# A change to a kernel

A Trainium2 kernel in raw Bass. Each change is traced through the code before it is run; then its result is given, and at the end why.

## The inputs

From the reference program:

~~~python
kernel_name = 'mk_vit_tower_d1_tok_img768_r4_f00210'
~~~

The reference program's inputs, by name, type and shape:

~~~text
x: float32 [16, 3, 64, 64]
L0_tok_W0: float32 [64, 48]
L0_tok_b0: float32 [64]
L0_tok_W1: float32 [64, 192]
L0_tok_b1: float32 [64]
L0_tok_W2: float32 [64, 768]
L0_tok_b2: float32 [64]
L0_tok_Wf: float32 [192, 192]
L0_tok_bf: float32 [192]
L0_tok_idx0: int32 [4096]
L0_tok_idx1: int32 [1024]
L0_tok_idx2: int32 [256]
L0_attn_W_attn: float32 [192, 576]
L0_attn_b_attn: float32 [576]
L0_attn_W_proj: float32 [192, 192]
L0_attn_b_proj: float32 [192]
L0_ffn_weights_in: float32 [21, 192]
L0_ffn_weights_out: float32 [21, 192]
~~~

## The kernel

This version passes the check below. Parts that the changes do not touch are left out, as marked.

~~~python
import concourse.bass as bass
from concourse import mybir
from contextlib import ExitStack
B, CH, IMG = 16, 3, 64
GP, EMB = 16, 64
D = 3 * EMB
S = IMG * IMG // GP
P = 128
TT = S // P
NT = B * TT
H, HS = 12, 16
HALF = D // 2
# ... lines 13 to 19 stand in the diff
KM = KQ + 2
G = 3
HG = H // G
SU = 9
SCALE = 0.25
class Image:
    def __init__(self, pair, off):
        self.pair, self.off = pair, off
        number = off if isinstance(pair, int) else None
        self.first, self.second, self.late, self.last = number == 0, number == 1, number == B - 2, number == B - 1
    def __add__(self, n):
        return Image(self.pair, self.off + n)
    def __sub__(self, n):
        return Image(self.pair, self.off - n)
# ... lines 34 to 40 stand in the diff
    ACT = mybir.ActivationFunctionType
    AX = mybir.AxisListType
    ctx = ExitStack()
    with ctx:
        def sb(name, shape, dt=fp32):
            return ctx.enter_context(nc.sbuf_tensor(name, shape, dt))
        def sem(name):
            return ctx.enter_context(nc.semaphore(name))
        ID = sb("ID", [P, P])
        CARRY = sb("CARRY", [1, 2])
        IDB = sb("IDB", [P, P], bf16)
        MASKQ = sb("MASKQ", [P, 4, P], bf16)
        W0S = sb("W0S", [EMB, GP * F0])
        W1S = sb("W1S", [HALF, 2, EMB])
        W2S = sb("W2S", [F2, GP, EMB])
# ... lines 56 to 63 stand in the diff
        BV = sb("BV", [P, D])
        BP = sb("BP", [P, D])
        I0 = sb("I0", [P, TT * GP], i32)
        I1 = sb("I1", [P, GP // 2], i32)
# ... lines 68 to 70 left out
        HT = sb("HT", [P, NT, D])
        ST = sb("ST", [P, NT, 6])
        MV = sb("MV", [P, NT, 2])
        VE = sb("VE", [P, NT])
        SD = sb("SD", [P, NT])
        RSTD = sb("RSTD", [P, NT])
        NMR = sb("NMR", [P, NT])
        XN = sb("XN", [P, TT, D])
        XNT = sb("XNT", [HALF, 2, S])
        PART = [sb(f"PART{i}", [HALF, 4, S], bf16) for i in range(PARTS)]
        RES = sb("RES", [HALF, 4, S])
# ... lines 82 to 85 left out
        MP = sb("MP", [P, G, TT, 2, HG], bf16)
        MT = sb("MT", [2 * HG, G, S], bf16)
        OT = sb("OT", [P, 3, S])
        RC = sb("RC", [P, TT, H])
        ON = sb("ON", [P, TT, D])
        ONT = sb("ONT", [HALF, 2, S])
# ... lines 92 to 98 stand in the diff
            G1 = tok("G1", [P, GP // 2, B * F1])
            G2 = tok("G2", [P, 2, B * F2])
            G0R = tok("G0R", [P, TT, B, GP * F0])
            G1R = tok("G1R", [P, B, HALF])
            G1T = tok("G1T", [HALF, 2, B, T1])
            G2T = tok("G2T", [F2, GP, B, T2])
            E1 = tok("E1", [EMB, B * T1])
            E2 = tok("E2", [EMB, B * T2])
# ... lines 107 to 122 stand in the diff
        g2_in, g1_in = sem("g2_in"), sem("g1_in")
        g1r_ok, g0r_ok = sem("g1r_ok"), sem("g0r_ok")
        g0_in = [sem(f"g0_in{t}") for t in range(TT)]
        pe_a, pe_d = sem("pe_a"), sem("pe_d")
        act_a, dve_d = sem("act_a"), sem("dve_d")
        va_init = sem("va_init")
        stat, var_ok, sd_ok, rstd_ok, nmr_ok = sem("stat"), sem("var_ok"), sem("sd_ok"), sem("rstd_ok"), sem("nmr_ok")
        xn_ok, xt_ps, xnt_ok, qk_ps, p0_ok, r_ok, p1_ok, p2_ok = [
            sem(n) for n in ("xn_ok", "xt_ps", "xnt_ok", "qk_ps", "p0_ok", "r_ok", "p1_ok", "p2_ok")]
        stored, stacked = [sem(f"stored_{w}") for w in "qk"], sem("stacked")
        v_ps, v_ok = sem("v_ps"), sem("v_ok")
        s_ps, max_ok, mh_ok, mp_ok, mt_ps, mt_ok = [
            sem(n) for n in ("s_ps", "max_ok", "mh_ok", "mp_ok", "mt_ps", "mt_ok")]
# ... lines 136 to 152 stand in the diff
        def _(sp):
            for t, src in ((I2, ix2), (I1, ix1), (I0, ix0)):
                sp.dma_start(t[:, :], src).then_inc(ld_idx, 16)
            sp.dma_start(ID[:, :], identf).then_inc(ld_const, 16)
            sp.dma_start(W2S[:, :, :], w2t.rearrange("(g f) e -> f g e", g=GP)).then_inc(ld_const, 16)
            sp.dma_start(W1S[:, :, :], w1t.rearrange("(g f) e -> f g e", g=2)).then_inc(ld_const, 16)
            sp.dma_start(WFS[:, :, :], wft.rearrange("(l e) o -> e l o", l=3)).then_inc(ld_const, 16)
            sp.dma_start(W0S[:, :], w0).then_inc(ld_const, 16)
            sp.dma_start(BC[:, :], bcol).then_inc(ld_const, 16)
            for t, src in ((BFB, bf), (BV, bv), (BP, bp)):
                sp.dma_start(t[:, :], src.rearrange("(a n) -> a n", a=1).broadcast_to([P, D])).then_inc(ld_const, 16)
            sp.dma_start(LH[GP * F0:P, :, :].rearrange("k (b t) n -> k b (t n)", b=B),
                         interp.rearrange("k (a n) -> k a n", a=1).broadcast_to([T2 + T1, B, S])).then_inc(ld_interp, 16)
            sp.dma_start(BQK[:, :], bqk).then_inc(ld_const, 16)
# ... lines 167 to 173 stand in the diff
            for b in range(B):
                r = (b % 8) * T2
                sp.dma_start(RH[GP * F0:GP * F0 + T2, b, :], Z2[r:r + T2, b // 8, :]).then_inc(ld_z2, 16)
            def step(b, par, has_front, has_own=True):
                def fixed(value):
                    return value if isinstance(value, int) else sp.snap(value)
                f = b + 1
                image, half, whole = fixed(f.count(1)), fixed(f.count(2, 1)), fixed(f.count(2, 2))
                in_dram = fixed(f.count(16 * PARTS, 16 * PARTS))
                in_rows = [fixed(b.count(G, g + 1)) for g in range(G)] if has_own else None
                view = parts[bass.ds(image, 1), :, :, :, :].rearrange("a n (w m) p s -> (a n) w (m p s)", w=2) if has_front else None
                def store(w, n):
                    if has_front:
                        sp.wait_ge((p0_ok, p1_ok, p2_ok)[n], half if w == 0 else whole)
                        sp.dma_start(parts[bass.ds(image, 1), n, 2 * w:2 * w + 2, :, :].rearrange("a m p s -> p (a m) s"),
                                     PART[n][:, 2 * w:2 * w + 2, :]).then_inc(stored[w], 16)
                def load(w, dst):
                    if has_front:
                        sp.wait_ge(stored[w], in_dram)
# ... lines 193 to 198 left out
                def maxima(g):
                    if has_own:
                        sp.wait_ge(mt_ok, in_rows[g])
# ... lines 202 to 222 left out
            for k in range(NT // 4):
                sp.wait_ge(o_ok, 2 * k + 2)
                sp.dma_start(out[4 * k * P:(4 * k + 4) * P, :].rearrange("(t p) d -> p t d", p=P),
                             OUTS[:, 2 * (k % 2):2 * (k % 2) + 2, :].rearrange("p a (t d) -> p (a t) d", d=D)).then_inc(out_ok[k % 2], 16)
            for n in range(2):
                sp.wait_ge(out_ok[n], 16 * (NT // 8))
        @block.gpsimd
        def _(pool):
# ... lines 231 to 239 left out
            for i in range(2):
                pool.memset(VA[i][:, :, :, HS:32], 0.0).then_inc(va_init, 1)
            pool.wait_ge(va_init, 2)
            for i in range(2):
                pool.memset(VA[i][:, :, :, HS:HS + 1], 1.0).then_inc(va_init, 1)
                pool.wait_ge(va_init, 3 + 2 * i)
# ... lines 246 to 253 stand in the diff
                                   ALU.subtract).then_inc(p2_ok, 1)
            def causal(b, g, own):
                n = 2 * g + own
                if not (b.first and n == 0):
                    pool.wait_ge(carried, b.count(6, n))
                pool.wait_ge(exp_ok, b.count(SU, 3 * g + 2 + own))
                pool.tensor_tensor(CARRY[:, 1:2], CARRY[:, 0:1], CARRY[:, 0:1], ALU.add).then_inc(carried, 1)
# ... lines 261 to 282 left out
                step(Image(i, 0), True, True)
                step(Image(i, 1), True, True)
            step(Image(0, B - 2), True, True)
# ... lines 286 to 291 stand in the diff
            job = 0
            def a_bank():
                return BANK[job % 4]
            for b in range(B):
                act.wait_ge(pe_a, job + 1)
                nc.scalar.copy(G2T[:, :, b, :], a_bank()[0:F2, 0:2 * P].rearrange("f (g t) -> f g t", t=T2)).then_inc(act_a, 1)
# ... lines 298 to 302 left out
            nc.scalar.copy(Z2[:, :, :], a_bank()[:, 0:2 * D].rearrange("p (a d) -> p a d", a=2)).then_inc(act_a, 1)
# ... lines 304 to 309 left out
            nc.scalar.copy(RH[0:GP * F0, :, :], C0[:, :].rearrange("p (a d) -> p a d", a=1).broadcast_to([GP * F0, B, D])).then_inc(act_a, 1)
# ... lines 311 to 317 left out
            act.wait_ge(var_ok, 1)
            nc.scalar.activation(SD[:, :], VE[:, :], ACT.Sqrt).then_inc(sd_ok, 1)
            def front(b):
                act.wait_ge(xt_ps, b.count(1, 1))
                nc.scalar.copy(XNT[:, :, :], BANK[MB][0:HALF, :].rearrange("p (k s) -> p k s", k=2)).then_inc(xnt_ok, 1)
            def first_part(b, w):
                act.wait_ge(qk_ps, b.count(2, w + 1))
                if not b.first:
                    act.wait_ge(stored[w], b.count(16 * PARTS))
# ... lines 327 to 330 left out
            def middle(b, w):
                act.wait_ge(r_ok, b.count(2, w + 1))
                nc.scalar.copy(PART[1][:, 2 * w:2 * w + 2, :], RES[:, 2 * w:2 * w + 2, :]).then_inc(p1_ok, 1)
            def outputs_t(b):
                act.wait_ge(t2_ps, b.count(1, 1))
                nc.scalar.copy(ONT[:, :, :], BANK[MA][0:HALF, :].rearrange("p (k s) -> p k s", k=2)).then_inc(ont_ok, 1)
            def out_group(b, late):
                if not b.first and not late:
                    act.wait_ge(t1_ps, b.count(2))
                if late:
                    act.wait_ge(av_ps, b.count(3, 3))
                    nc.scalar.copy(OT[:, 2, :], BANK[O_BANK[1]][:, 0:S]).then_inc(ot_ok, 1)
                else:
                    act.wait_ge(av_ps, b.count(3, 2))
                    nc.scalar.copy(OT[:, 0:2, :], BANK[O_BANK[0]][:, :].rearrange("p (g s) -> p g s", g=2)).then_inc(ot_ok, 1)
            def exp(b, par, v):
                act.wait_ge(st_ps, b.count(SU, v + 1))
                if not b.first and v % 3 == 0:
                    act.wait_ge(av_ps, (b - 1).count(3, v // 3 + 1))
                nc.scalar.activation(PT[:, v, :], BANK[T_BANK[(SU * par + v) % 2]][:, :], ACT.Exp, scale=SCALE).then_inc(exp_ok, 1)
            def maxima(b, g):
                act.wait_ge(mt_ps, b.count(G, g + 1))
                bank = MA if g == 0 else MB
                nc.scalar.copy(MT[:, g, :], BANK[bank][0:2 * HG, 0:S // 2].bitcast(bf16)).then_inc(mt_ok, 1)
            def step(b, par, has_ahead, has_front, has_back, has_old):
# ... lines 356 to 382 left out
                exp(b, par, 5)
# ... lines 384 to 391 left out
            with act.Fori(1, B // 2 - 1) as i:
                step(Image(i, 0), 0, True, True, True, True)
                step(Image(i, 1), 1, True, True, True, True)
# ... lines 395 to 419 stand in the diff
            job = 0
            def d_bank():
                return BANK[4 + job % 4]
            dve.wait_ge(g1_in, 16 * (GP // 2))
            nc.vector.tensor_copy(G1R[:, :, :].rearrange("p b (g f) -> p g b f", f=F1), G1[:, :, :].rearrange("p g (b f) -> p g b f", f=F1)).then_inc(g1r_ok, 1)
            for q in range(4):
                dve.wait_ge(pe_d, job + 1)
                nc.vector.tensor_copy(G1T[:, :, 4 * q:4 * q + 4, :],
                                      d_bank()[0:HALF, :].rearrange("p (b g t) -> p g b t", b=4, g=2)).then_inc(dve_d, 1)
                job += 1
            dve.wait_ge(pe_d, job + 1)
            nc.vector.tensor_tensor(CB[:, :], d_bank()[:, 0:D], BFB[:, :], ALU.add).then_inc(dve_d, 1)
# ... lines 432 to 436 left out
            for q in range(B // 2):
                dve.wait_ge(pe_d, job + 1)
                nc.vector.tensor_tensor(RH[T1:P, 2 * q:2 * q + 2, :], d_bank()[T1:P, 0:2 * D].rearrange("p (b d) -> p b d", b=2),
                                        CB[T1:P, :].rearrange("p (a d) -> p a d", a=1).broadcast_to([T1, 2, D]), ALU.add).then_inc(dve_d, 1)
                job += 1
            done = 0
            for t in range(TT):
# ... lines 444 to 446 left out
                for q in range(B // 2):
                    dve.wait_ge(pe_d, job + 1)
                    view = HT[:, :, :].rearrange("p (b t) d -> p b t d", t=TT)[:, 2 * q:2 * q + 2, t, :]
# ... lines 450 to 452 left out
                    for b in (2 * q, 2 * q + 1):
                        nc.vector.bn_stats(ST[:, TT * b + t, :], HT[:, TT * b + t, :]).then_inc(stat, 1)
                        done += 1
# ... lines 456 to 469 stand in the diff
                    dve.wait_ge(xt_ps, b.count(1))
                for t in range(TT):
                    k = b.count(TT, t)
                    ins = nc.vector.tensor_scalar(XN[:, t, :], HT[:, bass.ds(k, 1), :].rearrange("p a d -> p (a d)"),
                                                  RSTD[:, bass.ds(k, 1)], NMR[:, bass.ds(k, 1)], ALU.mult, ALU.add)
                ins.then_inc(xn_ok, 1)
            def row_max(b, par, u):
                dve.wait_ge(s_ps, b.count(SU, u + 1))
                if u % 3 == 0 and not b.first:
                    dve.wait_ge(mp_ok, (b - 1).count(G, u // 3 + 1))
                bank = BANK[S_BANK[(SU * par + u) % 2]]
                g, r = u // 3, u % 3
                if r == 0:
                    nc.vector.reduce_max(MX[:, 0, HG * g:HG * (g + 1)], bank[:, :].rearrange("p (h k) -> p h k", h=4), AX.X).then_inc(max_ok, 1)
                else:
                    nc.vector.reduce_max(MX[:, 1, HG * g + 2 * r - 2:HG * g + 2 * r], bank[:, :].rearrange("p (h k) -> p h k", h=2), AX.X).then_inc(max_ok, 1)
# ... lines 486 to 501 left out
            def normalise(b, t):
                dve.wait_ge(t1_ps, b.count(2, t + 1))
                o = BANK[T1_BANK[t]][:, 0:3 * P].rearrange("p (h c) -> p h c", h=H)
                nc.vector.reciprocal(RC[:, t, :], o[:, :, HS]).then_inc(rc_ok, 1)
                dve.wait_ge(rc_ok, b.count(2, t + 1))
                nc.vector.tensor_tensor(ON[:, t, :].rearrange("p (h c) -> p h c", h=H), o[:, :, 0:HS],
                                        RC[:, t, :].rearrange("p (h a) -> p h a", a=1).broadcast_to([P, H, HS]), ALU.mult).then_inc(on_ok, 1)
            def minus_max(b, g):
                dve.wait_ge(max_ok, b.count(SU, 3 * g + 3))
                if not b.first:
                    dve.wait_ge(mt_ps, (b - 1).count(G, g + 1))
                mx = MX[:, :, HG * g:HG * (g + 1)]
                nc.vector.tensor_scalar(MP[:, g, :, 0, :], mx, -1.0, None, ALU.mult).then_inc(mh_ok, 1)
                dve.wait_ge(mh_ok, b.count(G, g + 1))
                nc.vector.scalar_tensor_tensor(MP[:, g, :, 1, :], mx, -1.0, MP[:, g, :, 0, :], ALU.mult, ALU.subtract).then_inc(mp_ok, 1)
            def residual(b):
                dve.wait_ge(pj_ps, b.count(1, 1))
                hv = HT[:, bass.ds(b.count(TT), TT), :]
                nc.vector.tensor_tensor(H2[:, :, :], BANK[MA][:, 0:2 * D].rearrange("p (t d) -> p t d", t=2), hv, ALU.add).then_inc(h2_ok, 1)
            def residual_bias(b):
                hv = HT[:, bass.ds(b.count(TT), TT), :]
                dve.wait_ge(h2_ok, b.count(2, 1))
                nc.vector.tensor_tensor(H2[:, :, :], H2[:, :, :], BP[:, :].rearrange("p (a d) -> p a d", a=1).broadcast_to([P, 2, D]),
                                        ALU.add).then_inc(h2_ok, 1)
                dve.wait_ge(h2_ok, b.count(2, 2))
                for t in range(TT):
                    nc.vector.bn_stats(ST2[:, t, :], H2[:, t, :]).then_inc(st2_ok, 1)
                dve.wait_ge(st2_ok, b.count(2, 2))
                nc.vector.tensor_scalar(hv, H2[:, :, :], 1.0, None, ALU.mult)
                for t in range(TT):
                    nc.vector.bn_aggr(MV2[:, t, :], ST2[:, t, :]).then_inc(mv2_ok, 1)
                dve.wait_ge(mv2_ok, b.count(2, 2))
                nc.vector.tensor_scalar(MV[:, bass.ds(b.count(TT), TT), :], MV2[:, :, :], 1.0, None, ALU.mult).then_inc(mvh_ok, 1)
            def step(b, par, has_ahead, has_front, has_back, has_old):
# ... lines 536 to 549 left out
                if has_back:
                    normalise(b - 1, 0)
                    normalise(b - 1, 1)
# ... lines 553 to 560 left out
                if has_old:
                    residual_bias(b - 2)
            dve.wait_ge(nmr_ok, 1)
            norm(Image(0, 0))
            rest(Image(0, 0), 0)
# ... lines 566 to 571 stand in the diff
                step(Image(i, 0), 0, True, True, True, True)
# ... lines 573 to 628 stand in the diff
            ja, jd = 0, 0
            def a_bank():
                if ja >= 4:
                    pe.wait_ge(act_a, ja - 3 + (1 if ja >= 20 + 4 else 0))
                return BANK[ja % 4]
            def d_bank():
                if jd >= 4:
                    pe.wait_ge(dve_d, jd - 3)
                return BANK[4 + jd % 4]
            pe.wait_ge(g2_in, 32)
            for b in range(B):
                bank = a_bank()
                for g in range(2):
                    ins = nc.tensor.transpose(bank[0:F2, g * P:(g + 1) * P], G2[:, g, b * F2:(b + 1) * F2], ID[:, :])
# ... lines 643 to 664 left out
            nc.tensor.matmul(d_bank()[:, 0:D], BC[:, 0:1].broadcast_to([EMB, P]), WFS[:, 0, :], start=True, stop=True).then_inc(pe_d, 1)
# ... lines 666 to 717 left out
            def qk(b, w):
                pe.wait_ge(xnt_ok, b.count(1, 1))
                if w == 0 and not (b.first or b.second):
                    pe.wait_ge(mt_ok, (b - 2).count(G, G))
# ... lines 722 to 728 left out
            def v_proj(b):
                if b.first:
                    pe.wait_ge(r_ok, 2)
                else:
                    pe.wait_ge(mt_ok, (b - 1).count(G, 2))
# ... lines 734 to 738 left out
            def scores(b, par, u):
                n = SU * par + u
                if b.first:
                    if u >= 2:
                        pe.wait_ge(max_ok, u - 1)
                else:
                    pe.wait_ge(max_ok, b.count(SU, u - 1))
                bank = BANK[S_BANK[n % 2]]
                g, r = u // 3, u % 3
                if r == 0:
# ... lines 749 to 751 left out
                    nc.tensor.matmul(bank[:, :], IDB[:, :], MASKQ[:, :, :].rearrange("p a k -> p (a k)"), start=False, stop=True).then_inc(s_ps, 1)
# ... lines 753 to 758 left out
            def max_t(b, g, has_ahead=False):
                pe.wait_ge(mp_ok, b.count(G, g + 1))
# ... lines 761 to 770 left out
                if g > 0 and b.last:
                    pe.wait_ge(mt_ok, b.count(G, 0 if g == 1 else 2))
# ... lines 773 to 776 left out
            def scores_t(b, par, v):
                if b.first:
                    if v >= 2:
                        pe.wait_ge(exp_ok, v - 1)
                else:
                    pe.wait_ge(exp_ok, b.count(SU, v - 1))
                bank = BANK[T_BANK[(SU * par + v) % 2]]
                g, r = v // 3, v % 3
                if r == 0:
                    pe.wait_ge(m_in, b.count(G * 16, 16 * (g + 1)))
# ... lines 787 to 795 left out
            def weighted(b, par, g):
                pe.wait_ge(cut_ok, b.count(SU, 3 * g + 3))
                if g == 0 and not b.first:
                    pe.wait_ge(ot_ok, (b - 1).count(2, 1))
                if g == 2 and not b.first:
                    pe.wait_ge(on_ok, b.count(2))
# ... lines 802 to 812 left out
            def out_t(b, t):
                pe.wait_ge(ot_ok, b.count(2, 2))
                if t == 1:
                    pass
                elif b.first:
                    pe.wait_ge(mt_ok, b.count(G, G + 1))
                else:
                    pe.wait_ge(h2_ok, (b - 1).count(2, 1))
# ... lines 821 to 823 left out
            def on_t(b):
                pe.wait_ge(on_ok, b.count(2, 2))
# ... lines 826 to 829 left out
            def project(b):
                pe.wait_ge(ont_ok, b.count(1, 1))
                if not b.last and not b.late:
                    pe.wait_ge(mt_ok, b.count(G, 2 * G + 1))
# ... lines 834 to 893 left out
            last = Image(0, B - 1)
            scores_t(last, 1, 6)
            scores_t(last, 1, 7)
            weighted(last, 1, 1)
# ... lines 898 to 942 stand in the diff
    lo = np.floor(pos).astype(np.int32)
    hi = np.minimum(lo + 1, length - 1)
    w = (pos - lo).astype(np.float32)
    m = np.zeros((length, S), np.float32)
    np.add.at(m, (lo, np.arange(S)), np.float32(1) - w)
    np.add.at(m, (hi, np.arange(S)), w)
    return m
def kernel(x, L0_tok_W0, L0_tok_b0, L0_tok_W1, L0_tok_b1, L0_tok_W2, L0_tok_b2, L0_tok_Wf, L0_tok_bf,
           L0_tok_idx0, L0_tok_idx1, L0_tok_idx2, L0_attn_W_attn, L0_attn_b_attn, L0_attn_W_proj, L0_attn_b_proj,
           L0_ffn_weights_in, L0_ffn_weights_out):
    import numpy as np
    import concourse.bacc as bacc
    from concourse.bass_utils import run_bass_kernel_spmd
    x = np.asarray(x)
    def patches(p):
        h = IMG // p
        t = x.reshape(B, CH, h, p, h, p).transpose(2, 4, 0, 3, 5, 1)
        return t.reshape(h * h, B * p * p * CH)
    def by_width(a):
# ... lines 962 to 967 stand in the diff
    masked = np.float32(-2.0 ** 126)
    arrays = {
        "x0": patches(1), "x1": patches(2), "x2": patches(4),
# ... lines 971 to 973 left out
        "w0": np.asarray(L0_tok_W0), "w1t": np.asarray(L0_tok_W1).T, "w2t": np.asarray(L0_tok_W2).T,
        "wft": np.asarray(L0_tok_Wf).T, "bcol": np.stack([np.asarray(v) for v in (L0_tok_b0, L0_tok_b1, L0_tok_b2)], 1),
        "bf": np.asarray(L0_tok_bf),
# ... lines 977 to 984 stand in the diff
    }
    arrays = {n: np.ascontiguousarray(a) for n, a in arrays.items()}
    nc = bacc.Bacc("TRN2", target_bir_lowering=False, num_devices=1)
    args = [nc.dram_tensor(n, a.shape, mybir.dt.from_np(a.dtype), kind="ExternalInput").ap() for n, a in arrays.items()]
    out = nc.dram_tensor("out", (B * S, D), mybir.dt.float32, kind="ExternalOutput").ap()
    parts = nc.dram_tensor("parts", (B, PARTS, 4, HALF, S), mybir.dt.bfloat16, kind="Internal").ap()
# ... lines 991 to 993 left out
~~~

## The check

Each version is built for the chip and then run in the instruction-level simulator with its race detector on. The run must end, and the outputs must be finite and agree with the reference within bounds. A version can fail by a data race, a semaphore race, a deadlock, NaN or inf, wrong values, a read of memory that it has not written, or a refusal by the build. The simulator fills memory that was never written with NaN and refuses most reads of bytes that still belong to an earlier tile. The race detector takes semaphore waits and drains, with what follows from them, as order. Queue order serves between TensorE's matmuls and transposes, except in the row-tile case below; on another engine it does not order a compute instruction's write after an earlier compute instruction's read, whatever the distance. It also counts as data races, when nothing orders them, two engines on one PSUM bank and 32-partition quadrant, reads included; two matmuls from different row tiles of one tiling mode into one bank and quadrant; and two Pool instructions in which different Q7 cores both read or both write the same 16 partitions, the cores being counted from each operand's start partition. A wait on an engine's compute instruction covers its earlier compute instructions. Most reads of SBUF or PSUM bytes last written under another tensor's name are refused, padding included.

## Change 1, to the kernel above

~~~diff
--- before.py
+++ after.py
@@ -13,7 +13,11 @@
 F0, F1, F2 = CH, 4 * CH, 16 * CH
 T1, T2 = S // 4, S // 16
 NODES = 21
-NCO = 32
+NP = 32
+QD = 4
+NQ = NT // QD
+NH = NT // 2
+KO = 6 * NODES
 EPS = 1e-5
 PARTS = 3
 KQ = 6 * HS
@@ -34,7 +38,7 @@
     def count(self, per, more=0):
         return self.pair * (2 * per) + (self.off * per + more)
 def vit_tower_kernel(nc, x0, x1, x2, ix0, ix1, ix2, w0, w1t, w2t, wft, bcol, bf,
-                     wa, bqk, bv, wp, bp, wint, wext, identf, identb, maskq, interp,
+                     wa, bqk, bv, wp, bp, wint, wext, sel, identf, identb, maskq, interp,
                      out, parts):
     fp32, bf16, i32 = mybir.dt.float32, mybir.dt.bfloat16, mybir.dt.int32
     ALU = mybir.AluOpType
@@ -56,8 +60,9 @@
         WFS = sb("WFS", [EMB, 3, D])
         WA = sb("WA", [HALF, 2, 3 * D])
         WP = sb("WP", [HALF, 2, D])
-        WIN = sb("WIN", [HALF, 2, NODES])
-        WEX = sb("WEX", [NCO, D])
+        WIN = sb("WIN", [HALF, 2, NP])
+        SEL = sb("SEL", [KO, PARTS])
+        W6 = sb("W6", [KO, D], bf16)
         BC = sb("BC", [EMB, 3])
         BFB = sb("BFB", [P, D])
         BQK = sb("BQK", [HALF, 4])
@@ -92,7 +97,6 @@
         H2 = sb("H2", [P, TT, D])
         MV2 = sb("MV2", [P, TT, 2])
         ST2 = sb("ST2", [P, TT, 6])
-        CO = sb("CO", [P, NT, NCO])
         with ExitStack() as early:
             tok = lambda name, shape, dt=fp32: early.enter_context(nc.sbuf_tensor(name, shape, dt))
             G0 = tok("G0", [P, TT, GP, B * F0])
@@ -107,16 +111,23 @@
             Z2 = tok("Z2", [P, 2, D])
             LH = tok("LH", [P, NT, P])
             RH = tok("RH", [P, B, D])
+        WEX, WR = H2[0:KO, 0, :], H2[0:KO, 1, :]
+        WPART = ON[0:KO, :, :].rearrange("p t d -> p (t d)").bitcast(bf16)[:, 0:PARTS * D].rearrange("p (n d) -> p n d", n=PARTS)
         PT = sb("PT", [P, SU, 512])
-        X2 = sb("X2", [P, 4, D])
-        X2T = [sb(f"X2T{i}", [HALF, 2, P]) for i in range(4)]
-        LG = sb("LG", [P, NT, NODES])
+        X2 = sb("X2", [P, 2 * QD, D])
+        X2T = [sb(f"X2T{i}", [HALF, 2, QD * P]) for i in range(2)]
+        LGT = sb("LGT", [P, P])
+        LG = sb("LG", [P, NT, NP])
         GE = sb("GE", [P, NT, NODES])
         SG = sb("SG", [P, NT, NODES])
         NS = sb("NS", [P, NT, NODES])
         RE = sb("RE", [P, NT, 22])
         QQ = sb("QQ", [P, NT, 10])
-        COT = [sb(f"COT{i}", [NCO, P]) for i in range(4)]
+        QE = sb("QE", [P, NT, 12])
+        CO = sb("CO", [P, NT, NODES])
+        CR = sb("CR", [P, NT, NODES])
+        C6 = sb("C6", [P, NT, KO], bf16)
+        COT = [sb(f"COT{i}", [KO, QD * P], bf16) for i in range(2)]
         OUTS = sb("OUTS", [P, 4, 2 * D])
         BANK = [ctx.enter_context(nc.psum_tensor(f"bank{i}", [P, 512], fp32)) for i in range(8)]
         ld_idx, ld_const, ld_interp, ld_z2 = sem("ld_idx"), sem("ld_const"), sem("ld_interp"), sem("ld_z2")
@@ -136,17 +147,20 @@
         st_ps, exp_ok, av_ps, ot_ok, m_in, cut_ok, carried = [sem(n) for n in ("st_ps", "exp_ok", "av_ps", "ot_ok", "m_in", "cut_ok", "carried")]
         t1_ps, rc_ok, on_ok, t2_ps, ont_ok, pj_ps, h2_ok = [
             sem(n) for n in ("t1_ps", "rc_ok", "on_ok", "t2_ps", "ont_ok", "pj_ps", "h2_ok")]
+        w6_ok, x2p_ok, lgt_ok, lt_ps, ch_ok, cr_ok, cm_ok, c6_ok = [
+            sem(n) for n in ("w6_ok", "x2p_ok", "lgt_ok", "lt_ps", "ch_ok", "cr_ok", "cm_ok", "c6_ok")]
         st2_ok, mv2_ok, mvh_ok = sem("st2_ok"), sem("mv2_ok"), sem("mvh_ok")
         x2_ok, x2t_ps, x2t_ok, lg_ps, lg_ok, ge_ok, tree = [
             sem(n) for n in ("x2_ok", "x2t_ps", "x2t_ok", "lg_ps", "lg_ok", "ge_ok", "tree")]
         co_ok, cot_ps, cot_ok, o_ps, o_ok = [
             sem(n) for n in ("co_ok", "cot_ps", "cot_ok", "o_ps", "o_ok")]
         out_ok = [sem(f"out_ok{n}") for n in range(2)]
-        N_CONST = 16
+        N_CONST = 17
         S_BANK = [0, 1]
         T_BANK = [2, 3]
         O_BANK = [4, 5]
         MA, MB = 6, 7
+        OUT_BANK = [2, 3, 6, 7]
         T1_BANK = [MA, O_BANK[1]]
         block = ctx.enter_context(nc.Block())
         @block.sync
@@ -167,7 +181,8 @@
             sp.dma_start(WA[:, :, :], wa.rearrange("(k p) n -> p k n", k=2)).then_inc(ld_const, 16)
             sp.dma_start(WP[:, :, :], wp.rearrange("(k p) n -> p k n", k=2)).then_inc(ld_const, 16)
             sp.dma_start(WIN[:, :, :], wint.rearrange("(k p) n -> p k n", k=2)).then_inc(ld_const, 16)
-            sp.dma_start(WEX[:, :], wext).then_inc(ld_const, 16)
+            sp.dma_start(WEX, wext).then_inc(ld_const, 16)
+            sp.dma_start(SEL[:, :], sel).then_inc(ld_const, 16)
             sp.dma_start(IDB[:, :], identb).then_inc(ld_const, 16)
             sp.dma_start(MASKQ[:, :, :], maskq.rearrange("q (a k) -> q a k", a=1).broadcast_to([P, 4, P])).then_inc(ld_const, 16)
             sp.wait_ge(act_a, 18)
@@ -246,8 +261,7 @@
                 pool.memset(KS[i][KQ:KM, :, :], 1.0).then_inc(va_init, 1)
                 pool.wait_ge(va_init, 4 + 2 * i)
             pool.memset(CARRY[:, :], 0.0).then_inc(va_init, 1)
-            pool.memset(CO[:, :, 0:1], 0.0).then_inc(va_init, 1)
-            pool.wait_ge(va_init, 8)
+            pool.wait_ge(va_init, 7)
             def low(b, w):
                 pool.wait_ge(p1_ok, b.count(2, w + 1))
                 pool.tensor_tensor(PART[2][:, 2 * w:2 * w + 2, :], RES[:, 2 * w:2 * w + 2, :], PART[1][:, 2 * w:2 * w + 2, :],
@@ -286,6 +300,13 @@
             step(Image(0, B - 1), False, True)
             causal(Image(0, B - 1), 2, 0)
             causal(Image(0, B - 1), 2, 1)
+            for k in range(NQ):
+                pool.wait_ge(nmr_ok, 2 if k < NQ - 1 else 3)
+                if k >= 2:
+                    pool.wait_ge(x2t_ps, k - 1)
+                for j in range(QD * k + 2, QD * k + 4):
+                    ins = nc.gpsimd.tensor_scalar(X2[:, j % (2 * QD), :], HT[:, j, :], RSTD[:, j:j + 1], NMR[:, j:j + 1], ALU.mult, ALU.add)
+                ins.then_inc(x2p_ok, 1)
         @block.scalar
         def _(act):
             act.wait_ge(ld_const, 16 * N_CONST)
@@ -395,25 +416,64 @@
             step(Image(0, B - 2), 0, False, True, True, True)
             step(Image(0, B - 1), 1, False, False, True, True)
             last = Image(0, B - 1)
-            for v in range(6, 9):
-                exp(last, 1, v)
+            exp(last, 1, 6)
+            exp(last, 1, 7)
             out_group(last, False)
+            exp(last, 1, 8)
+            act.wait_ge(var_ok, 2)
+            lim = NT - QD
+            nc.scalar.activation(SD[:, 0:lim], VE[:, 0:lim], ACT.Sqrt).then_inc(sd_ok, 1)
             out_group(last, True)
+            def tokens_t(k):
+                act.wait_ge(x2t_ps, k + 1)
+                if k >= 2:
+                    act.wait_ge(lg_ps, k - 1)
+                for c in range(2):
+                    nc.scalar.copy(X2T[k % 2][:, c, :], BANK[2 * (k % 2) + c][0:HALF, :]).then_inc(x2t_ok, 1)
+            def logits_t(k):
+                act.wait_ge(lg_ps, k + 1)
+                if k >= 1:
+                    act.wait_ge(lt_ps, k)
+                nc.scalar.copy(LGT[:, :], BANK[MB][:, 0:P]).then_inc(lgt_ok, 1)
+            def gelu(u):
+                act.wait_ge(lg_ok, u + 1)
+                rows = slice(u * NH, (u + 1) * NH)
+                nc.scalar.activation(GE[:, rows, :], LG[:, rows, 0:NODES], ACT.Gelu).then_inc(ge_ok, 1)
+            def coefficient_parts(u):
+                rows = slice(u * NH, (u + 1) * NH)
+                act.wait_ge(co_ok, u + 1)
+                nc.scalar.copy(C6[:, rows, 0:3 * NODES].rearrange("p t (a n) -> p t a n", a=3),
+                               CO[:, rows, :].rearrange("p t (a n) -> p t a n", a=1).broadcast_to([P, NH, 3, NODES])).then_inc(ch_ok, 1)
+                act.wait_ge(cr_ok, u + 1)
+                nc.scalar.copy(C6[:, rows, 3 * NODES:5 * NODES].rearrange("p t (a n) -> p t a n", a=2),
+                               CR[:, rows, :].rearrange("p t (a n) -> p t a n", a=1).broadcast_to([P, NH, 2, NODES])).then_inc(cm_ok, 1)
+            def coefficients_t(k):
+                act.wait_ge(cot_ps, k + 1)
+                if k >= 2:
+                    act.wait_ge(o_ps, 2 * (k - 1))
+                nc.scalar.copy(COT[k % 2][:, :], BANK[k % 2][0:KO, 0:QD * P // 2].bitcast(bf16)).then_inc(cot_ok, 1)
+            tokens_t(0)
+            tokens_t(1)
+            logits_t(0)
             outputs_t(last)
-            act.wait_ge(var_ok, 2)
-            nc.scalar.activation(SD[:, :], VE[:, :], ACT.Sqrt).then_inc(sd_ok, 1)
-            for k in range(NT):
-                act.wait_ge(x2t_ps, k + 1)
-                if k >= 4:
-                    act.wait_ge(lg_ps, k - 3)
-                nc.scalar.copy(X2T[k % 4][:, :, :], BANK[k % 2][0:HALF, 0:2 * P].rearrange("p (k s) -> p k s", k=2)).then_inc(x2t_ok, 1)
-            act.wait_ge(lg_ok, NT // 8)
-            nc.scalar.activation(GE[:, :, :], LG[:, :, :], ACT.Gelu).then_inc(ge_ok, 1)
-            for k in range(NT):
-                act.wait_ge(cot_ps, k + 1)
-                if k >= 4:
-                    act.wait_ge(o_ps, (k - 4) // 2 + 1)
-                nc.scalar.copy(COT[k % 4][:, :], BANK[k % 2][0:NCO, 0:P]).then_inc(cot_ok, 1)
+            for k in range(2, NQ - 1):
+                tokens_t(k)
+                logits_t(k - 1)
+            logits_t(NQ - 2)
+            act.wait_ge(var_ok, 3)
+            nc.scalar.activation(SD[:, lim:NT], VE[:, lim:NT], ACT.Sqrt).then_inc(sd_ok, 1)
+            gelu(0)
+            tokens_t(NQ - 1)
+            logits_t(NQ - 1)
+            coefficient_parts(0)
+            coefficients_t(0)
+            coefficients_t(1)
+            gelu(1)
+            coefficients_t(2)
+            coefficients_t(3)
+            coefficient_parts(1)
+            for k in range(NQ // 2, NQ):
+                coefficients_t(k)
         @block.vector
         def _(dve):
             dve.wait_ge(ld_const, 16 * N_CONST)
@@ -456,14 +516,16 @@
             dve.wait_ge(stat, NT)
             for k in range(NT):
                 nc.vector.bn_aggr(MV[:, k, :], ST[:, k, :]).then_inc(stat, 1)
-            def rstd(round_):
-                nc.vector.tensor_scalar(VE[:, :], MV[:, :, 1], EPS, None, ALU.add).then_inc(var_ok, 1)
+            def variances(lo, hi):
+                nc.vector.tensor_scalar(VE[:, lo:hi], MV[:, lo:hi, 1], EPS, None, ALU.add).then_inc(var_ok, 1)
+            def rstd(round_, lo, hi):
                 dve.wait_ge(sd_ok, round_)
-                nc.vector.reciprocal(RSTD[:, :], SD[:, :]).then_inc(rstd_ok, 1)
+                nc.vector.reciprocal(RSTD[:, lo:hi], SD[:, lo:hi]).then_inc(rstd_ok, 1)
                 dve.wait_ge(rstd_ok, round_)
-                nc.vector.scalar_tensor_tensor(NMR[:, :], MV[:, :, 0], -1.0, RSTD[:, :], ALU.mult, ALU.mult).then_inc(nmr_ok, 1)
+                nc.vector.scalar_tensor_tensor(NMR[:, lo:hi], MV[:, lo:hi, 0], -1.0, RSTD[:, lo:hi], ALU.mult, ALU.mult).then_inc(nmr_ok, 1)
             dve.wait_ge(stat, 2 * NT)
-            rstd(1)
+            variances(0, NT)
+            rstd(1, 0, NT)
             dve.wait_ge(va_init, 6)
             def norm(b):
                 if not b.first:
@@ -566,6 +628,18 @@
             rest(Image(0, 0), 1)
             values(Image(0, 0), 0)
             norm(Image(0, 1))
+            nc.vector.tensor_copy(WPART[:, 0, :], WEX).then_inc(w6_ok, 1)
+            dve.wait_ge(w6_ok, 1)
+            nc.vector.tensor_tensor(WR, WEX, WPART[:, 0, :], ALU.subtract).then_inc(w6_ok, 1)
+            dve.wait_ge(w6_ok, 2)
+            nc.vector.tensor_copy(WPART[:, 1, :], WR).then_inc(w6_ok, 1)
+            dve.wait_ge(w6_ok, 3)
+            nc.vector.tensor_tensor(WPART[:, 2, :], WR, WPART[:, 1, :], ALU.subtract).then_inc(w6_ok, 1)
+            dve.wait_ge(w6_ok, 4)
+            nc.vector.tensor_scalar(W6[:, :], WPART[:, 0, :], SEL[:, 0:1], None, ALU.mult).then_inc(w6_ok, 1)
+            for n in range(1, PARTS):
+                dve.wait_ge(w6_ok, 4 + n)
+                nc.vector.scalar_tensor_tensor(W6[:, :], WPART[:, n, :], SEL[:, n:n + 1], W6[:, :], ALU.mult, ALU.add).then_inc(w6_ok, 1)
             step(Image(0, 0), 0, True, True, False, False)
             step(Image(0, 1), 1, True, True, True, False)
             with dve.Fori(1, B // 2 - 1) as i:
@@ -573,56 +647,84 @@
                 step(Image(i, 1), 1, True, True, True, True)
             step(Image(0, B - 2), 0, False, True, True, True)
             step(Image(0, B - 1), 1, False, False, True, True)
+            dve.wait_ge(mvh_ok, B - 2)
+            lim = NT - QD
+            variances(0, lim)
             residual(Image(0, B - 2))
             residual_bias(Image(0, B - 2))
-            normalise(Image(0, B - 1), 0)
-            normalise(Image(0, B - 1), 1)
-            residual(Image(0, B - 1))
-            residual_bias(Image(0, B - 1))
-            dve.wait_ge(mvh_ok, B)
-            rstd(2)
-            dve.wait_ge(nmr_ok, 2)
-            for k in range(NT):
-                if k >= 4:
-                    dve.wait_ge(x2t_ps, k - 3)
-                nc.vector.tensor_scalar(X2[:, k % 4, :], HT[:, k, :], RSTD[:, k:k + 1], NMR[:, k:k + 1], ALU.mult, ALU.add).then_inc(x2_ok, 1)
-                if k % 8 == 7 and k > 8:
-                    g = k // 8 - 1
-                    dve.wait_ge(lg_ps, 8 * (g + 1))
-                    nc.vector.tensor_copy(LG[:, 8 * g:8 * g + 8, :], BANK[4 + g % 2][:, 0:8 * NODES].rearrange("p (t n) -> p t n", t=8)).then_inc(lg_ok, 1)
-            g = NT // 8 - 1
-            dve.wait_ge(lg_ps, NT)
-            nc.vector.tensor_copy(LG[:, 8 * g:8 * g + 8, :], BANK[4 + g % 2][:, 0:8 * NODES].rearrange("p (t n) -> p t n", t=8)).then_inc(lg_ok, 1)
+            rstd(2, 0, lim)
+            def norm2(k):
+                dve.wait_ge(nmr_ok, 2 if k < NQ - 1 else 3)
+                if k >= 2:
+                    dve.wait_ge(x2t_ps, k - 1)
+                for j in range(QD * k, QD * k + 2):
+                    ins = nc.vector.tensor_scalar(X2[:, j % (2 * QD), :], HT[:, j, :], RSTD[:, j:j + 1], NMR[:, j:j + 1], ALU.mult, ALU.add)
+                ins.then_inc(x2_ok, 1)
             links = [0]
             def link(ins):
                 links[0] += 1
                 ins.then_inc(tree, 1)
                 dve.wait_ge(tree, links[0])
-            dve.wait_ge(lg_ok, NT // 8)
-            nc.vector.tensor_scalar(SG[:, :, :], LG[:, :, :], 0.0, None, ALU.is_gt).then_inc(tree, 1)
-            nc.vector.tensor_scalar(NS[:, :, :], LG[:, :, :], 0.0, None, ALU.is_le).then_inc(tree, 1)
-            links[0] += 2
-            link(nc.vector.memset(RE[:, :, 0:1], 1.0))
-            for lo, hi in ((0, 1), (1, 3), (3, 7), (7, 10)):
-                kids = RE[:, :, 2 * lo + 1:2 * hi + 1].rearrange("p t (n c) -> p t n c", c=2)
-                nc.vector.tensor_tensor(kids[:, :, :, 0], RE[:, :, lo:hi], NS[:, :, lo:hi], ALU.mult).then_inc(tree, 1)
-                links[0] += 1
-                link(nc.vector.tensor_tensor(kids[:, :, :, 1], RE[:, :, lo:hi], SG[:, :, lo:hi], ALU.mult))
-            link(nc.vector.reduce_sum(RE[:, :, 21:22].rearrange("p t a -> p (t a)"), RE[:, :, 15:20], AX.X))
-            link(nc.vector.tensor_scalar(RE[:, :, 20:21], RE[:, :, 21:22], -1.0, 6.0, ALU.mult, ALU.add))
-            dve.wait_ge(ge_ok, 1)
-            nc.vector.tensor_tensor(CO[:, :, 21:32], RE[:, :, 10:21], GE[:, :, 10:21], ALU.mult).then_inc(tree, 1)
-            links[0] += 1
-            link(nc.vector.tensor_tensor(QQ[:, :, :], RE[:, :, 0:10], GE[:, :, 0:10], ALU.mult))
-            kids = CO[:, :, 1:21].rearrange("p t (n c) -> p t n c", c=2)
-            nc.vector.tensor_tensor(kids[:, :, :, 0], QQ[:, :, :], NS[:, :, 0:10], ALU.mult).then_inc(co_ok, 1)
-            nc.vector.tensor_tensor(kids[:, :, :, 1], QQ[:, :, :], SG[:, :, 0:10], ALU.mult).then_inc(co_ok, 1)
-            for k in range(NT // 2):
-                dve.wait_ge(o_ps, k + 1)
-                if k >= 4:
-                    dve.wait_ge(out_ok[k // 2 % 2], 16 * (k // 4))
-                nc.vector.tensor_tensor(OUTS[:, k % 4, :], BANK[4 + k % 2][:, 0:2 * D], HT[:, 2 * k:2 * k + 2, :].rearrange("p t d -> p (t d)"),
-                                        ALU.add).then_inc(o_ok, 1)
+            def walk(u):
+                rows = slice(u * NH, (u + 1) * NH)
+                dve.wait_ge(lt_ps, (u + 1) * NQ // 2)
+                nc.vector.tensor_copy(LG[:, rows, :], BANK[O_BANK[u]][:, :].rearrange("p (t n) -> p t n", t=NH)).then_inc(lg_ok, 1)
+                dve.wait_ge(lg_ok, u + 1)
+                nc.vector.tensor_scalar(SG[:, rows, :], LG[:, rows, 0:NODES], 0.0, None, ALU.is_gt).then_inc(tree, 1)
+                nc.vector.tensor_scalar(NS[:, rows, :], LG[:, rows, 0:NODES], 0.0, None, ALU.is_le).then_inc(tree, 1)
+                links[0] += 2
+                link(nc.vector.memset(RE[:, rows, 0:1], 1.0))
+                for lo, hi in ((0, 1), (1, 3), (3, 7), (7, 10)):
+                    kids = RE[:, rows, 2 * lo + 1:2 * hi + 1].rearrange("p t (n c) -> p t n c", c=2)
+                    nc.vector.tensor_tensor(kids[:, :, :, 0], RE[:, rows, lo:hi], NS[:, rows, lo:hi], ALU.mult).then_inc(tree, 1)
+                    links[0] += 1
+                    link(nc.vector.tensor_tensor(kids[:, :, :, 1], RE[:, rows, lo:hi], SG[:, rows, lo:hi], ALU.mult))
+                link(nc.vector.reduce_sum(RE[:, rows, 21:22].rearrange("p t a -> p (t a)"), RE[:, rows, 15:20], AX.X))
+                link(nc.vector.tensor_scalar(RE[:, rows, 20:21], RE[:, rows, 21:22], -1.0, 6.0, ALU.mult, ALU.add))
+            def coefficients(u):
+                rows = slice(u * NH, (u + 1) * NH)
+                dve.wait_ge(ge_ok, u + 1)
+                nc.vector.tensor_tensor(QE[:, rows, 0:11], RE[:, rows, 10:21], GE[:, rows, 10:21], ALU.mult).then_inc(tree, 1)
+                nc.vector.memset(CO[:, rows, 0:1], 0.0).then_inc(tree, 1)
+                links[0] += 2
+                link(nc.vector.tensor_tensor(QQ[:, rows, :], RE[:, rows, 0:10], GE[:, rows, 0:10], ALU.mult))
+                nc.vector.tensor_tensor(QE[:, rows, 11:12], QQ[:, rows, 9:10], SG[:, rows, 9:10], ALU.mult).then_inc(tree, 1)
+                kids = CO[:, rows, 1:21].rearrange("p t (n c) -> p t n c", c=2)
+                nc.vector.tensor_tensor(kids[:, :, :, 0], QQ[:, rows, :], NS[:, rows, 0:10], ALU.mult).then_inc(tree, 1)
+                links[0] += 2
+                link(nc.vector.tensor_tensor(kids[:, :, 0:9, 1], QQ[:, rows, 0:9], SG[:, rows, 0:9], ALU.mult))
+                nc.vector.reduce_sum(CO[:, rows, 20:21].rearrange("p t a -> p (t a)"), QE[:, rows, :], AX.X).then_inc(co_ok, 1)
+                dve.wait_ge(ch_ok, u + 1)
+                nc.vector.tensor_tensor(CR[:, rows, :], CO[:, rows, :], C6[:, rows, 0:NODES], ALU.subtract).then_inc(cr_ok, 1)
+                dve.wait_ge(cm_ok, u + 1)
+                nc.vector.tensor_tensor(C6[:, rows, 5 * NODES:], CR[:, rows, :], C6[:, rows, 3 * NODES:4 * NODES], ALU.subtract).then_inc(c6_ok, 1)
+            def output(k):
+                for j in range(2 * k, 2 * k + 2):
+                    dve.wait_ge(o_ps, j + 1)
+                    if j >= 4:
+                        dve.wait_ge(out_ok[j // 2 % 2], 16 * (j // 4))
+                    nc.vector.tensor_tensor(OUTS[:, j % 4, :], BANK[OUT_BANK[j % 4]][:, 0:2 * D], HT[:, 2 * j:2 * j + 2, :].rearrange("p t d -> p (t d)"),
+                                            ALU.add).then_inc(o_ok, 1)
+            norm2(0)
+            normalise(Image(0, B - 1), 0)
+            normalise(Image(0, B - 1), 1)
+            norm2(1)
+            norm2(2)
+            residual(Image(0, B - 1))
+            residual_bias(Image(0, B - 1))
+            dve.wait_ge(mvh_ok, B)
+            variances(lim, NT)
+            for k in range(3, 6):
+                norm2(k)
+            walk(0)
+            norm2(NQ - 2)
+            rstd(3, lim, NT)
+            norm2(NQ - 1)
+            coefficients(0)
+            walk(1)
+            coefficients(1)
+            for k in range(NQ):
+                output(k)
         @block.tensor
         def _(pe):
             pe.wait_ge(ld_const, 16 * N_CONST)
@@ -898,45 +1000,90 @@
             scores_t(last, 1, 8)
             project(Image(0, B - 2))
             weighted(last, 1, 2)
+            def tokens_t(k):
+                pe.wait_ge(x2_ok, k + 1)
+                pe.wait_ge(x2p_ok, k + 1)
+                if k == 0:
+                    pe.wait_ge(max_ok, SU * B)
+                elif k == 1:
+                    pe.wait_ge(exp_ok, SU * B)
+                else:
+                    pe.wait_ge(x2t_ok, 2 * (k - 1))
+                for c in range(2):
+                    for j in range(QD):
+                        ins = nc.tensor.transpose(BANK[2 * (k % 2) + c][0:HALF, j * P:(j + 1) * P],
+                                                  X2[:, (QD * k + j) % (2 * QD), c * HALF:(c + 1) * HALF], ID[:, :])
+                ins.then_inc(x2t_ps, 1)
+            def logits(k):
+                pe.wait_ge(x2t_ok, 2 * (k + 1))
+                if k == 0:
+                    pe.wait_ge(mt_ok, G * B)
+                else:
+                    pe.wait_ge(lgt_ok, k)
+                for c in range(2):
+                    for j in range(QD):
+                        ins = nc.tensor.matmul(BANK[MB][NP * j:NP * (j + 1), 0:P], WIN[:, c, :], X2T[k % 2][:, c, j * P:(j + 1) * P],
+                                               start=c == 0, stop=c == 1, skip_group_check=True)
+                ins.then_inc(lg_ps, 1)
+            def logits_back(k):
+                pe.wait_ge(lgt_ok, k + 1)
+                u = k // (NQ // 2)
+                if k % (NQ // 2) == 0:
+                    if u == 0:
+                        pe.wait_ge(ot_ok, 2 * B - 1)
+                    else:
+                        pe.wait_ge(on_ok, 2 * B)
+                c = k % (NQ // 2) * P
+                nc.tensor.transpose(BANK[O_BANK[u]][:, c:c + P], LGT[:, :], ID[:, :]).then_inc(lt_ps, 1)
+            tokens_t(0)
             out_t(last, 0)
             out_t(last, 1)
+            tokens_t(1)
+            logits(0)
             on_t(last)
+            tokens_t(2)
             project(last)
-            def logits(k):
-                pe.wait_ge(x2t_ok, k + 1)
-                if k % 8 == 0 and k >= 16:
-                    pe.wait_ge(lg_ok, k // 8 - 1)
-                for c in range(2):
-                    ins = nc.tensor.matmul(BANK[4 + (k // 8) % 2][:, (k % 8) * NODES:(k % 8 + 1) * NODES], X2T[k % 4][:, c, :], WIN[:, c, :],
-                                           start=c == 0, stop=c == 1)
-                ins.then_inc(lg_ps, 1)
-            for k in range(NT):
-                pe.wait_ge(x2_ok, k + 1)
-                if k >= 2:
-                    pe.wait_ge(x2t_ok, k - 1)
-                for c in range(2):
-                    ins = nc.tensor.transpose(BANK[k % 2][0:HALF, c * P:(c + 1) * P], X2[:, k % 4, c * HALF:(c + 1) * HALF], ID[:, :])
-                ins.then_inc(x2t_ps, 1)
-                if k >= 1:
-                    logits(k - 1)
-            logits(NT - 1)
+            logits_back(0)
+            logits(1)
+            for k in range(3, NQ - 1):
+                tokens_t(k)
+                logits_back(k - 2)
+                logits(k - 1)
+            logits_back(NQ - 3)
+            logits(NQ - 2)
+            tokens_t(NQ - 1)
+            logits_back(NQ - 2)
+            logits(NQ - 1)
+            logits_back(NQ - 1)
+            def coefficients_t(k):
+                pe.wait_ge(c6_ok, k // (NQ // 2) + 1)
+                if k == 0:
+                    pe.wait_ge(x2t_ok, 2 * NQ)
+                elif k >= 2:
+                    pe.wait_ge(cot_ok, k - 1)
+                for j in range(QD):
+                    ins = nc.tensor.transpose(BANK[k % 2][0:KO, j * P // 2:(j + 1) * P // 2].bitcast(bf16), C6[:, QD * k + j, :], IDB[:, :])
+                ins.then_inc(cot_ps, 1)
             def output(k):
                 pe.wait_ge(cot_ok, k + 1)
-                if k % 2 == 0 and k >= 4:
-                    pe.wait_ge(o_ok, k // 2 - 1)
-                ins = nc.tensor.matmul(BANK[4 + (k // 2) % 2][:, (k % 2) * D:(k % 2 + 1) * D], COT[k % 4][:, :], WEX[:, :], start=True, stop=True)
-                if k % 2:
+                for i in range(2):
+                    j = 2 * k + i
+                    if j == 2:
+                        pe.wait_ge(h2_ok, 2 * B)
+                    elif j == 3:
+                        pe.wait_ge(lgt_ok, NQ)
+                    elif j >= 4:
+                        pe.wait_ge(o_ok, j - 3)
+                    for t in range(2):
+                        ins = nc.tensor.matmul(BANK[OUT_BANK[j % 4]][:, t * D:(t + 1) * D],
+                                               COT[k % 2][:, (2 * i + t) * P:(2 * i + t + 1) * P], W6[:, :], start=True, stop=True)
                     ins.then_inc(o_ps, 1)
-            pe.wait_ge(co_ok, 2)
-            pe.wait_ge(lg_ok, NT // 8)
-            pe.wait_ge(va_init, 8)
-            for k in range(NT):
-                if k >= 2:
-                    pe.wait_ge(cot_ok, k - 1)
-                nc.tensor.transpose(BANK[k % 2][0:NCO, 0:P], CO[:, k, :], ID[:, :]).then_inc(cot_ps, 1)
-                if k >= 1:
+            pe.wait_ge(w6_ok, 4 + PARTS)
+            for k in range(NQ):
+                coefficients_t(k)
+                if k:
                     output(k - 1)
-            output(NT - 1)
+            output(NQ - 1)
 def _interp(length):
     import numpy as np
     pos = np.clip((np.arange(S, dtype=np.float32) + np.float32(0.5)) * np.float32(length / S) - np.float32(0.5), 0, length - 1)
@@ -962,6 +1109,7 @@
         return a.reshape(a.shape[:-1] + (2, H, HS)).swapaxes(-1, -2).reshape(a.shape)
     w_attn, b_attn = np.asarray(L0_attn_W_attn), np.asarray(L0_attn_b_attn)
     i0, i1, i2 = (np.asarray(i) for i in (L0_tok_idx0, L0_tok_idx1, L0_tok_idx2))
+    win = np.asarray(L0_ffn_weights_in)
     wout = np.asarray(L0_ffn_weights_out)
     bf16 = mybir.dt.np(mybir.dt.bfloat16)
     tri = np.tril(np.ones((P, P), bool))
@@ -977,8 +1125,9 @@
         "wa": np.concatenate([by_width(w_attn[:, :2 * D]), w_attn[:, 2 * D:]], 1), "bqk": by_width(b_attn[:2 * D]).reshape(4, HALF).T,
         "bv": b_attn[2 * D:],
         "wp": np.asarray(L0_attn_W_proj), "bp": np.asarray(L0_attn_b_proj),
-        "wint": np.asarray(L0_ffn_weights_in).T,
-        "wext": wout[np.array(list(range(NODES)) + [NODES - 1] * (NCO - NODES))],
+        "wint": np.concatenate([win, np.zeros((NP - NODES, D), np.float32)]).T,
+        "wext": np.concatenate([wout] * 6),
+        "sel": np.repeat(np.eye(PARTS, dtype=np.float32)[[0, 1, 2, 0, 1, 0]], NODES, 0),
         "identf": np.eye(P, dtype=np.float32), "identb": np.eye(P, dtype=np.float32).astype(bf16),
         "maskq": np.where(tri, np.float32(0), masked).astype(bf16),
         "interp": np.concatenate([_interp(T2), _interp(T1)]),
~~~

### Trace

1. Hunks in order.
- Constants: NP=32, QD=4, NQ=8, NH=16, KO=126.
- WIN becomes [96,2,32]. SEL and bf16 W6 are new. WEX and WR alias H2, and WPART aliases ON.
- Late SBUF: X2 has 8 slots, X2T 2, COT 2. LGT, QE, CR and C6 are new, and CO is moved.
- Eight semaphores are added, N_CONST goes from 16 to 17, and OUT_BANK=[2,3,6,7].
- SP: the WEX load goes to H2, and a SEL load is added.
- Pool: the CO memset goes, the wait falls from 8 to 7, and half of the X2 tiles are computed there.
- ACT: new tail. DVE: split variances/rstd, W6 preparation, new tail. PE: new tail.
- Host: padded `wint`, sixfold `wext`, `sel`.

2. Constants and loads. One DMA is added to ld_const (SEL) and WEX stays one, so 17 matches. WEX is written under H2's name and read under it. DVE waits `16 * N_CONST` at its start. WPART needs 3*192=576 bf16 out of ON's 768. Late tensors: PT 18432, X2 6144, X2T 8192, C6 8064, OUTS 6144, LG 4096, others about 21 KB, near 72 KB in all. That is below the early group, where G2T, LH and RH alone take 45 KB and eight tensors more of 4 to 8 KB follow. The persistent part shrinks by more than CO's 4096 bytes. Space closes.

3. W6 preparation on DVE. Each instruction increments w6_ok and the next waits 1, 2, 3, 4, then 5 and 6 (`4 + n`), so every same-engine read after write is waited. Does `normalise` later overwrite ON while the seventh instruction still reads WPART[2]? `normalise(b, 0)` waits t1_ps. PE reaches that only past `pe.wait_ge(mp_ok...)` and max_ok waits, met by DVE instructions issued after the preparation, and a wait on an engine's compute instruction covers its earlier compute instructions. Closed. H2's last reader is the fourth instruction, waited by `w6_ok, 4`. PE waits `4 + PARTS` = 7.

4. Statistics. After step 15, residual_bias has run for images 0..13, so mvh_ok is 14 = `B - 2` and lim=28 tiles matches. var_ok goes to 2, ACT writes SD[0:28], sd_ok 2, rstd_ok 2, nmr_ok 2. The RSTD overwrite follows older norm reads, because ACT's sd_ok 2 came after var_ok 2, a later DVE instruction. Image 14 touches HT 28,29 and image 15 touches 30,31. For k<7, norm2 reads at most tile 27. For k=7 both engines wait nmr_ok 3, issued after mvh_ok 16. No overlap.

5. X2 slots. DVE writes 4k, 4k+1 and Pool writes 4k+2, 4k+3, modulo 8. k=2 waits x2t_ps 1 and k=7 waits 6, which is transpose k-2. Separate semaphores x2_ok and x2p_ok are both awaited by PE. Pool touches only SBUF, with [P,1] scalars.

6. tokens_t banks. k=0 uses banks 0,1 after max_ok 144, k=1 uses 2,3 after exp_ok 144, k=2 waits x2t_ok 2, k=7 waits 12. Each ACT call increments twice, so this is copy k-2. X2T reuse waits lg_ps k-1.

7. logits. M=32, K=96, outputs at partitions 0, 32, 64, 96 of bank 7, columns 0:128. Does `start` on four groups in one bank erase another? The Trainium skill's PSUM page says the clear covers bank by written quadrant; each group owns one quadrant, so c=1 adds correctly. All use row start 0, so they are not different row tiles. The tensor-engine page allows output starts at 0/32/64/96. First write waits mt_ok 48, the last maxima copy out of MB. Later ones wait lgt_ok k. All 128 partitions are written before ACT copies them.

8. logits_back. Column 128k'+32j+n becomes t=4k'+j, n, matching `(t n)` with t=16. Bank 4 waits ot_ok 31, the last non-late OT copy. Bank 5 waits on_ok 32, the last normalise. LGT overwrite waits lt_ps k.

9. Is there a cycle in the tail? ACT does exp 6, exp 7, OT, exp 8, Sqrt. PE's scores_t 8 precedes project(14), so DVE's residual(14) finishes and rstd(2) follows; tokens_t(0) can go. PE's out_t, tokens_t(1), logits(0), on_t match ACT's tokens_t(0), tokens_t(1), logits_t(0), outputs_t. tokens_t(3) needs norm2(3), after residual(15), after project(15), which is earlier on PE. tokens_t(6) needs norm2(6), after walk(0), which needs lt_ps 4, given by logits_back(3) at PE's k=5. tokens_t(7) needs sd_ok 3: ACT's logits_t(6) needs lg_ps 7 and lt_ps 6, both issued earlier. No cycle there.

10. Coefficient tail, the tightest place. PE does ct0, ct1, out0, ct2, out1, ct3, then output(2) blocks at o_ok 1. DVE outputs start only after coefficients(1), which needs ACT's gelu(1) and coefficient_parts(1). ACT first needs coefficients_t(3): cot_ps 4 and o_ps 4. ct3 is issued before output(2), and outputs 0 and 1 give o_ps 4 needing only h2_ok 32 and lgt_ok 8. ACT proceeds, c6_ok reaches 2, DVE gives o_ok. No deadlock.

11. Banks at the end. ct0 waits x2t_ok 16, which frees banks 0..3 together. Bank 6 waits h2_ok 32, bank 7 lgt_ok 8, later j waits o_ok j-3. COT reuse waits o_ps 2(k-1), the reader of k-2. The OUTS waits keep 16*(j//4), matching SP's stores.

12. Data. The tree count advances by the unlinked increments plus each link: 2 then 1, 2 then 1 in `coefficients`. CO columns 1..19 come from kids, 0 from the memset. Column 20 is the sum of eleven leaves and QQ9*SG9, as the twelve duplicated weight rows gave before. C6 is hi,hi,hi,mid,mid,low against w0,w1,w2,w0,w1,w0, a close fp32 substitute. C6's ACT writes reach PE through ch_ok and cm_ok, waited by DVE before c6_ok. The bf16 transpose writes 64 fp32 words per tile with an even unit-step run, and ACT reads exactly 512 bf16.

13. CO's removed memset: Pool's increments drop from 8 to 7, the printed wait follows, PE's wait of 8 is removed, DVE's 6 stays valid. Hidden lines do not show another use.

14. Forecast: no place leads to a failure. The riskiest new access is ACT's COT copy and output chain across the two halves, closed by `act.wait_ge(o_ps, 2 * (k - 1))` together with ct3 preceding output(2). The column-tiled logits rest on builder acceptance, which the engine page supports. A pass is expected.

Verdict before the run: it passes the check (chance of passing: 82 in 100).

### Result

The version passed the check.

## Why change 1 passed

A near version failed with a data race:

~~~text
RaceCondition: Single-core race (core 0)
WRITE(WEX) without proper synchronization with prior op WRITE(G0) that updates g0_in0 to 16, but this WRITE only waited on g0_in0 >= 0. Both are SDMA packets (numbered per (queue, engine) ring, over the whole run, in the order their producers registered them): prior is packets on SWDGE queue 0 (qPoolDynamic) engines 0,1,2,3,4,5,6,7,8,9,10,11,12,13,14,15 (#10 on engine 0); current is packets on HWDGE queue of SP (qSPDynamicHW) engines 0,1,2,3,4,5,6,7,8,9,10,11,12,13 (#17 on engine 0): different DMA queues, and nothing but a waited semaphore orders packets across queues. Remedy: wait the earlier [cut]
[cut]
~~~

From that version to this one (the hunks that bear on the fault; one other is left out):

~~~diff
--- before.py
+++ after.py
@@ -112,7 +112,6 @@
             LH = tok("LH", [P, NT, P])
             RH = tok("RH", [P, B, D])
-        WEX = sb("WEX", [KO, D])
-        WR = sb("WR", [KO, D])
-        WPART = sb("WPART", [KO, PARTS, D], bf16)
+        WEX, WR = H2[0:KO, 0, :], H2[0:KO, 1, :]
+        WPART = ON[0:KO, :, :].rearrange("p t d -> p (t d)").bitcast(bf16)[:, 0:PARTS * D].rearrange("p (n d) -> p n d", n=PARTS)
         PT = sb("PT", [P, SU, 512])
         X2 = sb("X2", [P, 2 * QD, D])
@@ -183,5 +182,5 @@
             sp.dma_start(WP[:, :, :], wp.rearrange("(k p) n -> p k n", k=2)).then_inc(ld_const, 16)
             sp.dma_start(WIN[:, :, :], wint.rearrange("(k p) n -> p k n", k=2)).then_inc(ld_const, 16)
-            sp.dma_start(WEX[:, :], wext).then_inc(ld_const, 16)
+            sp.dma_start(WEX, wext).then_inc(ld_const, 16)
             sp.dma_start(SEL[:, :], sel).then_inc(ld_const, 16)
             sp.dma_start(IDB[:, :], identb).then_inc(ld_const, 16)
@@ -1047,8 +1046,11 @@
             logits_back(0)
             logits(1)
-            for k in range(3, NQ):
+            for k in range(3, NQ - 1):
                 tokens_t(k)
                 logits_back(k - 2)
                 logits(k - 1)
+            logits_back(NQ - 3)
+            logits(NQ - 2)
+            tokens_t(NQ - 1)
             logits_back(NQ - 2)
             logits(NQ - 1)
~~~

The easiest place to break was where `WEX` lives. SP loads it among the first constants, before any printed SP wait. The `early` stack is still in use then: Pool's DMAs are filling `G0`.

The near version declared `WEX = sb("WEX", [KO, D])` right after the `with ExitStack() as early:` block. Those bytes had just been given back and are the ones `G0` holds. The message names this pair: WRITE(WEX) on SP's queue against WRITE(G0) on Pool's queue, with only `g0_in0 >= 0` waited. It also states the deciding rule: only a waited semaphore orders packets across queues. The exact shared addresses are likely, from the allocation order.

This version uses `WEX, WR = H2[0:KO, 0, :], H2[0:KO, 1, :]`. `H2` is declared before the early block, so it overlaps no token tensor. `WPART` sits in `ON`, also declared before it. DVE waits for all 17 constants before the first read, and its `w6_ok` waits up to 4 end the reads of `H2`. The last read of `ON` is the seventh instruction, whose `w6_ok` 7 DVE itself does not wait for; it is ordered before `normalise` through waits on later DVE instructions, such as PE's in step 3.

The near version also ran `tokens_t(7)` on PE ahead of `logits(6)`. That transpose needs `sd_ok` 3, which ACT gives only after `logits_t(6)`, which needs `lg_ps` 7. This would be a cycle (not run). Here `logits(NQ - 2)` stands before `tokens_t(NQ - 1)`.

On a chip. No chip run of this version is shown, and a pass in the simulator leaves that open.

The trace in hindsight. The forecast was right. Steps 3 and 9 did most of the work: the `w6_ok` chain, and `logits(6)` with `logits_back(5)` issued before `tokens_t(7)`. Step 2 noted that `WEX` lies in `H2`, but never asked whether the load could meet the early token tensors, the risk that the near run shows.

Step 2, "eight tensors more of 4 to 8 KB": the printed ones are seven (`G0`, `G1`, `G2`, `G0R`, `G1R`, `G1T`, `E1`); `E2` takes 1024 bytes. The space conclusion stands.

Step 10, "needing only h2_ok 32 and lgt_ok 8": outputs 0 and 1 also wait `cot_ok` 1 and 2.

Step 13 rested on left-out Pool lines. The simulator accepts them, and the build accepts the column-tiled logits.

To carry over. When a constant loaded at kernel start gets a new SBUF home, check that the home is not space reused from a scoped group whose own DMAs may still be in flight. When a PE tail is reordered, follow each wait through the other engines' issue order.
